# A change to a kernel

A Trainium2 kernel in raw Bass for eight cores. Each change is traced through the code before it is run; then its result is given, and at the end why.

## The inputs

From the reference program:

~~~python
kernel_name = 'mk_xattn_ffn_d1_seqx_r2_94c7ef'
~~~

The reference program's inputs, by name, type and shape, before any split over the cores:

~~~text
x: float32 [16, 224, 512]
ctx_1024: float32 [16, 750, 512]
mask_BxS2_ik0: int32 [16, 750]
L0_xattn_Wq: float32 [512, 512]
L0_xattn_bq: float32 [512]
L0_xattn_Wk: float32 [512, 512]
L0_xattn_bk: float32 [512]
L0_xattn_Wv: float32 [512, 512]
L0_xattn_bv: float32 [512]
L0_xattn_Wo: float32 [512, 512]
L0_xattn_bo: float32 [512]
L0_ffn_w_gate: float32 [2048, 512]
L0_ffn_w_up: float32 [2048, 512]
L0_ffn_w_down: float32 [512, 2048]
~~~

## The kernel

This version passes the check below. Parts that the changes do not touch are left out, as marked.

~~~python
from contextlib import ExitStack, contextmanager
import concourse.bass as bass
from concourse import mybir
ALU = mybir.AluOpType
ACT = mybir.ActivationFunctionType
AX = mybir.AxisListType
F32 = mybir.dt.float32
F32R = mybir.dt.float32r
# ... lines 9 to 14 stand in the diff
B = BATCH // CORES
NH, HD = 16, 32
INNER = 2048
KC, IC = H // P, INNER // P
TOK = B * SQ
QT = SQ // 2
TILES = TOK // QT
WIN = 192
CH = WIN // 2
KEYS = B * WIN
STARTS = [SK - WIN, SK - 2 * WIN, SK - 3 * WIN, 0]
OVERLAP = 4 * WIN - SK
NWIN = len(STARTS)
UH = NH // 2
UNITS = B * NH // UH
PAIRS = UH // 2
VC = HD + 1
VP = 3 * VC
ROWS = 3 * HD
AUG = ROWS + 3
FULL = 256
QPAD, KPAD = FULL - SQ, FULL - WIN
QW = UH * SQ + QPAD
SCALE = HD ** -0.5
MASKED = -(2.0 ** 100)
MAGIC = 12582912.0
EPS = 1e-5
NBLK = INNER // 512
FREE = INNER * H // P
CHUNKS = 4
CF = FREE // CHUNKS
PRODUCTS = ((0, 0), (0, 1), (1, 0))
FFN_WEIGHTS = ("gate", "up", "down")
HALF = INNER // 2
LATE_ROOM = 2 * (2 * KC * (H + TOK) + 2 * QW) + 4 * NH * VP
LATE = IC * H + 2 * INNER + 2 * 2 * 512 + 2 * INNER + IC * QT + 2 * 2 * H + 2 * 2 * 2 * KC * QT
EARLY_ROOM = 2 * 2 * QW
EARLY = 2 * 2 * 2 * KC * QT + 2 * H + 2 * H + 2 * KC * QT
def at_least(eng, sem, value):
    if value > 0:
        eng.wait_ge(sem, value)
@contextmanager
def phase_semaphores(nc, tag):
    with ExitStack() as ctx:
        yield lambda name: ctx.enter_context(nc.semaphore(tag + name))
@contextmanager
def cleared_semaphores(nc, tag):
    taken = []
    def sem(name):
        taken.append(nc.alloc_semaphore(name=tag + name))
        return taken[-1]
    yield sem
    nc.all_engine_barrier()
    nc.clear_and_free_semaphores(taken)
    nc.all_engine_barrier()
class Ternary:
    def __init__(self, nc, c, d, ctx):
        sem = lambda n: ctx.enter_context(nc.semaphore("t_" + n))
# ... lines 73 to 79 stand in the diff
            sp.wait_ge(self.done[k], m)
        rows = self.d[FFN_WEIGHTS[m]].rearrange("(a p) n -> p a n", p=P)
        a = rows.shape[1] // CHUNKS
        sp.dma_start(self.c["raw"][:, k * CF:(k + 1) * CF].rearrange("p (a n) -> p a n", a=a),
                     rows[:, k * a:(k + 1) * a]).then_inc(self.loaded[k], 16)
    def magnitude(self, act, m, k, junk):
        at_least(act, self.summed, CHUNKS * m + k)
        act.wait_ge(self.loaded[k], 16 * (m + 1))
        self.nc.scalar.activation(junk, self.c["raw"][:, k * CF:(k + 1) * CF], ACT.Abs,
                                  accum_out=self.c["part"][:, m, k:k + 1]).then_inc(self.summed, 1)
    def total(self, pe, m, out):
        pe.wait_ge(self.summed, CHUNKS * (m + 1))
        self.nc.tensor.matmul(out, self.c["ones"][:], self.c["part"][:, m, :], start=True, stop=True,
                              skip_group_check=True).then_inc(self.totalled, 1)
    def mean(self, dve, m, tot):
        c, nc = self.c, self.nc
        dve.wait_ge(self.totalled, m + 1)
        nc.vector.tensor_reduce(c["wsum"][:, m:m + 1], tot, AX.X, ALU.add).then_inc(self.mean_chain, 1)
        dve.wait_ge(self.mean_chain, 2 * m + 1)
        nc.vector.tensor_scalar(c["wmean"][:, m:m + 1], c["wsum"][:, m:m + 1], 1.0 / (INNER * H), 1e-5,
                                ALU.mult, ALU.max).then_inc(self.mean_chain, 1)
        dve.wait_ge(self.mean_chain, 2 * m + 2)
        nc.vector.reciprocal(c["winv"][:, m:m + 1], c["wmean"][:, m:m + 1]).then_inc(self.inverted, 1)
    def scale(self, eng, ops, m, k):
# ... lines 104 to 122 stand in the diff
        for k in range(CHUNKS):
            pe.wait_ge(self.done[k], m + 1)
    def chunk(self, m, k):
        return self.flat(m)[:, k * CF:(k + 1) * CF]
    def flat(self, m):
        return self.c[FFN_WEIGHTS[m]][:].rearrange("p a n -> p (a n)")
class Split:
    def __init__(self, nc, sem, name, raw, parts):
        self.nc, self.raw, self.parts = nc, raw, parts
        self.loaded, self.hi, self.lo = sem(name + "_loaded"), sem(name + "_hi"), sem(name + "_lo")
    def load(self, sp, src):
        sp.dma_start(self.raw, src.rearrange("(c p) n -> p c n", p=P)).then_inc(self.loaded, 16)
    def high(self, act):
        act.wait_ge(self.loaded, 16)
        self.nc.scalar.activation(self.parts[:, 0], self.raw, ACT.Copy).then_inc(self.hi, 1)
    def low(self, eng, ops, k=slice(None)):
        eng.wait_ge(self.hi, 1)
        ops.tensor_tensor(self.parts[:, 1, k], self.raw[:, k], self.parts[:, 0, k].bitcast(F32), ALU.subtract).then_inc(self.lo, 1)
class KeysValues:
    def __init__(self, nc, c, d, sem, room, tag, w, out, pK, pV, general=False):
        sb = lambda n, s, t: room.enter_context(nc.sbuf_tensor(tag + n, s, t))
        self.nc, self.c, self.d, self.w, self.out, self.pK, self.pV = nc, c, d, w, out, pK, pV
        flat = lambda t: t.rearrange("p (c n) -> p c n", c=KC)
        self.general = general
        if general:
            self.ctx = sb("ctx", [P, 2, KC, KEYS], F32R)
            self.wk = self.wv = c["wo"]
            raw = c["up"][:].rearrange("p c n -> p (c n)").bitcast(F32)
            raw_k = raw_v = flat(raw[:, 0:KC * H])
            raw_ctx = flat(raw[:, KC * H:KC * (H + KEYS)])
            staged = [t[0:CH].rearrange("k a t -> k (a t)")[:, 0:H].bitcast(F32) for t in out]
        else:
            self.wk, self.wv = sb("wk", [P, 2, KC, H], F32R)[:], sb("wv", [P, 2, KC, H], F32R)[:]
            self.ctx = sb("ctx", [P, 2, KC, KEYS], F32R)
            raw_k, raw_v = (flat(c["raw"][:, k * CF:(k + 1) * CF]) for k in (1, 2))
# ... lines 158 to 200 left out
    def high_keys(self, act, m, stored=None, before=0):
# ... lines 202 to 204 left out
        self.nc.scalar.activation(self.out[m][:, 0, 0:KEYS], self.pK[m][:, 0:KEYS], ACT.Identity,
                                  bias=self.c["bias"][:, KC + m:KC + m + 1]).then_inc(self.k_hi, 1)
    def low_keys(self, dve, m):
        dve.wait_ge(self.k_hi, m + 1)
        self.nc.vector.scalar_tensor_tensor(out=self.out[m][:, 1, 0:KEYS], in0=self.pK[m][:, 0:KEYS],
                                            scalar=self.c["bias"][:, KC + m:KC + m + 1],
                                            in1=self.out[m][:, 0, 0:KEYS].bitcast(F32),
                                            op0=ALU.add, op1=ALU.subtract).then_inc(self.k_lo, 1)
# ... lines 213 to 218 left out
        for sem, value in others:
# ... lines 220 to 228 left out
    def masked_values(self, act, j):
# ... lines 230 to 233 left out
        self.nc.scalar.activation(self.v32[j % 2], self.pV[j % 2][0:CH, :], ACT.Copy,
                                  scale=self.c["mask_col"][:, self.w, j % 2, j // 2:j // 2 + 1]).then_inc(self.v_taken, 1)
# ... lines 236 to 242 left out
    def middle_part(self, act, j):
        act.wait_ge(self.v_rest, j + 1)
        self.nc.scalar.activation(self.part(j, 1), self.heads(self.v1f[j % 2]), ACT.Copy).then_inc(self.v_mid, 1)
# ... lines 246 to 271 left out
class Projection:
    def __init__(self, nc, c, d, ctx, tern, room, spare):
        sb = lambda n, s, t: room.enter_context(nc.sbuf_tensor("j_" + n, s, t))
        sem = lambda n: ctx.enter_context(nc.semaphore("j_" + n))
        self.nc, self.c, self.d, self.tern = nc, c, d, tern
# ... lines 277 to 290 left out
        chunk = lambda k: c["raw"][:, k * CF:(k + 1) * CF].rearrange("p (c n) -> p c n", c=KC)
# ... lines 292 to 316 left out
    def next_loads(self, sp):
# ... lines 318 to 321 left out
        sp.dma_start(self.c["bias"][:], d["bias"]).then_inc(self.small_loaded, 16)
# ... lines 323 to 370 left out
    def pool_constants(self, pool):
# ... lines 372 to 378 left out
        nc.gpsimd.memset(c["unmagic"][:], -MAGIC).then_inc(self.ident_ready, 1)
# ... lines 380 to 415 left out
    def dve_start(self, dve):
# ... lines 417 to 425 left out
        nc.vector.tensor_scalar(self.veps[:], self.mv[:, :, 1], EPS, None, ALU.add).then_inc(self.veps_ready, 1)
# ... lines 427 to 429 left out
        for j in range(TILES):
            nc.vector.tensor_scalar(self.xt(j), self.xt(j), self.mv[:, j, 0:1], self.rstd[:, j:j + 1],
                                    ALU.subtract, ALU.mult).then_inc(self.normed, 1)
# ... lines 433 to 438 left out
    def low_queries(self, dve, m):
        dve.wait_ge(self.q_hi, m + 1)
        self.nc.vector.scalar_tensor_tensor(out=self.out[m][:, 1, :], in0=self.pQ[m][:, 0:TOK], scalar=self.c["bias"][:, m:m + 1],
                                            in1=self.out[m][:, 0, :].bitcast(F32), op0=ALU.add, op1=ALU.subtract).then_inc(self.q_lo, 1)
    def masks(self, dve):
# ... lines 444 to 453 left out
        nc.vector.tensor_scalar(self.mbias, self.mask_w, -MASKED, MASKED, ALU.mult, ALU.add).then_inc(self.mask_chain, 1)
# ... lines 455 to 471 left out
    def parts_of_bv(self, dve):
        dve.wait_ge(self.bv_hi, 1)
        self.nc.vector.scalar_tensor_tensor(out=self.c["minus_bv"][:], in0=self.bv_high[:].bitcast(F32), scalar=self.c["ident"][0:2, 1:2],
                                            in1=self.bv_rows, op0=ALU.mult, op1=ALU.subtract).then_inc(self.bv_lo, 1)
# ... lines 476 to 479 left out
    def act_start(self, act):
        nc, c = self.nc, self.c
        self.s_wq.high(act)
        for j in range(TILES):
            act.wait_ge(self.turned, j + 1)
            nc.scalar.activation(c["xT"][:, 0, :, j * QT:(j + 1) * QT], self.turned_x(j), ACT.Copy).then_inc(self.hi_ready, 1)
# ... lines 486 to 488 left out
    def high_queries(self, act, m):
        act.wait_ge(self.q_ready, m + 1)
        self.nc.scalar.activation(self.out[m][:, 0, :], self.pQ[m][:, 0:TOK], ACT.Identity,
                                  bias=self.c["bias"][:, m:m + 1]).then_inc(self.q_hi, 1)
    def act_rest(self, act):
        nc, kv, tern = self.nc, self.kv, self.tern
# ... lines 495 to 500 left out
        nc.scalar.activation(self.bv_high[:], self.bv_rows, ACT.Copy).then_inc(self.bv_hi, 1)
# ... lines 502 to 544 left out
        pe.wait_ge(self.mask_col_done, 1)
        pe.wait_ge(self.bv_lo, 1)
        for j in range(4):
            kv.pe_values(pe, j)
def flag_phase(nc, p):
    with nc.Block() as block:
        @block.sync
        def _(sp):
            p.first_loads(sp)
        @block.gpsimd
        def _(pool):
            p.pool_constants(pool)
        @block.vector
        def _(dve):
            p.dve_flag(dve)
        @block.scalar
        def _(act):
            p.act_count(act)
def projection_phase(nc, p):
    tern = p.tern
    with nc.Block() as block:
        @block.sync
        def _(sp):
            p.next_loads(sp)
            p.rest_loads(sp)
            p.last_loads(sp)
            for k in range(CHUNKS):
                tern.load(sp, 1, k)
            for t in p.q_loaded:
                sp.wait_ge(t, 16 * 3)
            for t in p.kv.k_loaded:
                sp.wait_ge(t, 16 * 4)
        @block.gpsimd
# ... lines 578 to 596 stand in the diff
            p.pe_rest(pe)
            tern.total(pe, 0, p.pM[:, 0:CHUNKS])
def place(n):
    return n % 2, n // 2
class Ffn:
    CA, CB = 7, 8
    def __init__(self, nc, c, d, tern, ctx, tile):
        sem = lambda n: ctx.enter_context(nc.semaphore("m_" + n))
        self.nc, self.c, self.d, self.tern, self.att = nc, c, d, tern, None
        tile("down", [P, IC, H], BF16)
        self.h = tile("h", [QT, INNER], F32)
        self.sl = [tile(f"sl{i}", [QT, 512], F32) for i in range(2)]
        self.hq = [tile(f"hq{i}", [QT, INNER], BF16) for i in range(2)]
        self.hqT = tile("hqT", [P, IC, QT], BF16)
        self.y = [tile(f"y{i}", [QT, H], F32) for i in range(2)]
        self.oT = [None, None] + [tile(f"oT{t}", [P, 2, KC, QT], F32R) for t in (2, 3)]
        tile("rest_of_late_room", [P, LATE_ROOM - LATE], BF16)
        self.oT[0:2] = [tile(f"oT{t}", [P, 2, KC, QT], F32R) for t in (0, 1)]
        self.xn = tile("xn", [QT, H], F32)
        self.xq = [tile(f"xq{i}", [QT, H], BF16) for i in range(2)]
        self.xqT = [tile(f"xqT{i}", [P, KC, QT], BF16) for i in range(2)]
        tile("rest_of_early_room", [P, EARLY_ROOM - EARLY], BF16)
        self.x1_all = tile("x1", [QT, TILES * H], F32)
        self.x1 = [self.x1_all[:, t * H:(t + 1) * H] for t in range(TILES)]
        self.unused = tile("unused", [QT, 1], F32)
        self.stats, self.mv = tile("stats", [QT, 6], F32), tile("mv", [QT, 2], F32)
        self.veps, self.rstd = tile("veps", [QT, 1], F32), tile("rstd", [QT, 1], F32)
        self.amax, self.clip, self.qs = tile("amax", [QT, 1], F32), tile("clip", [QT, 1], F32), tile("qs", [QT, 2], F32)
        self.gu, self.dq = ([tile(f"{n}{t}", [QT, k], F32) for t in range(TILES)] for n, k in (("gu", 2), ("dq", 1)))
        self.hmax, self.hclip, self.hs = tile("hmax", [QT, NBLK + 1], F32), tile("hclip", [QT, 1], F32), tile("hs", [QT, 2], F32)
        bank = c["bank"]
        self.pT, self.pX, self.pG, self.pU, self.pD = bank[0], bank[1], bank[2:4], bank[4:6], bank[7]
        self.pH, self.pH0, self.pH1 = (bank[i].bitcast(BF16).rearrange("p (k t) -> p k t", t=P) for i in (6, 0, 1))
# ... lines 630 to 658 left out
    def biased(self, pool, t):
        pool.wait_ge(self.bo_loaded, 16)
        pool.wait_ge(self.x_loaded[t], 16)
        self.nc.gpsimd.tensor_tensor(self.x1[t], self.x1[t], self.c["bo"][0:QT, :], ALU.add).then_inc(self.x_biased, 1)
# ... lines 663 to 745 left out
    def high_o(self, act, t):
        act.wait_ge(self.o_turned, t + 1)
        self.nc.scalar.activation(self.oT[t][:, 0], self.turned_o, ACT.Copy).then_inc(self.o_hi, 1)
    def place_x(self, act, t):
        act.wait_ge(self.xq_turned, t + 1)
        at_least(act, self.gu_ready, NBLK * (t - 1))
        self.nc.scalar.activation(self.xqT[t % 2][:], self.turned_x, ACT.Copy).then_inc(self.xq_placed, 1)
    def silu(self, act, t, n):
        act.wait_ge(self.gu_ready, NBLK * t + n + 1)
        at_least(act, self.h_ready, NBLK * t + n - 1)
        self.nc.scalar.activation(self.sl[n % 2][:], self.pG[n % 2][0:QT, :], ACT.Silu, scale=self.gu[t][:, 0:1]).then_inc(self.sl_ready, 1)
    def place_h(self, act, t, g):
# ... lines 758 to 760 left out
        self.nc.scalar.activation(self.hqT[:, 8 * g:8 * g + 8, :], self.hidden_bank(t, g)[:, :, 0:QT], ACT.Copy).then_inc(self.h_placed, 1)
    def place_first(self, act):
        act.wait_ge(self.h_turned, 2 * TILES - 1)
        act.wait_ge(self.d_ready, TILES - 1)
        self.nc.scalar.activation(self.hqT[:, 0:4, :], self.pH[:, 0:4, 0:QT], ACT.Copy).then_inc(self.h_placed, 1)
# ... lines 766 to 769 left out
    def scale_h(self, act, t, g):
        act.wait_ge(self.chain_b, self.CB * t + self.CB)
        half = self.h[:, g * HALF:(g + 1) * HALF]
        self.nc.scalar.activation(half, half, ACT.Copy, scale=self.hs[:, 1:2], bias=MAGIC).then_inc(self.h_scaled[g], 1)
# ... lines 774 to 776 left out
    def residual(self, dve, t):
        dve.wait_ge(self.a_ready, t + 1)
        dve.wait_ge(self.x_biased, t + 1)
        self.nc.vector.tensor_tensor(self.x1[t], self.pX[0:QT, :], self.x1[t], ALU.add).then_inc(self.x1_ready, 1)
    def moments(self, dve, t):
# ... lines 782 to 786 left out
        self.nc.vector.tensor_scalar(self.veps[:], self.mv[:, 1:2], EPS, None, ALU.add).then_inc(self.veps_ready, 1)
    def scaled(self, dve, t):
        dve.wait_ge(self.rstd_ready, t + 1)
        self.nc.vector.tensor_scalar(self.xn[:], self.x1[t], self.mv[:, 0:1], self.rstd[:], ALU.subtract, ALU.mult).then_inc(self.chain_a, 1)
        dve.wait_ge(self.chain_a, self.CA * t + 2)
        self.nc.vector.tensor_reduce(self.amax[:], self.xn[:], AX.X, ALU.max, apply_absolute_value=True).then_inc(self.chain_a, 1)
    def quantised(self, dve, t):
        dve.wait_ge(self.tern.mean_chain, 4)
        dve.wait_ge(self.chain_a, self.CA * t + 3)
        self.nc.vector.tensor_scalar(self.clip[:], self.amax[:], 1e-5, None, ALU.max).then_inc(self.chain_a, 1)
        dve.wait_ge(self.chain_a, self.CA * t + 4)
        self.nc.vector.reciprocal(self.qs[:, 0:1], self.clip[:]).then_inc(self.chain_a, 1)
        self.nc.vector.tensor_scalar(self.gu[t][:], self.c["wmean"][0:QT, 0:2], self.clip[:], 1.0 / 127.0, ALU.mult, ALU.mult).then_inc(self.chain_a, 1)
        dve.wait_ge(self.chain_a, self.CA * t + 6)
        self.nc.vector.tensor_scalar(self.qs[:, 1:2], self.qs[:, 0:1], 127.0, None, ALU.mult).then_inc(self.chain_a, 1)
        dve.wait_ge(self.chain_a, self.CA * t + 7)
        self.nc.vector.tensor_scalar(self.xn[:], self.xn[:], self.qs[:, 1:2], MAGIC, ALU.mult, ALU.add).then_inc(self.xq_scaled, 1)
        dve.wait_ge(self.xq_scaled, t + 1)
        at_least(dve, self.xq_turned, t - 1)
        self.nc.vector.tensor_scalar(self.xq[t % 2][:], self.xn[:], -MAGIC, 127.0, ALU.add, ALU.min).then_inc(self.xq_ready, 1)
    def gated(self, dve, t, n):
# ... lines 808 to 810 left out
        self.nc.vector.tensor_tensor(self.h[:, n * 512:(n + 1) * 512], self.sl[n % 2][:], self.pU[n % 2][0:QT, :], ALU.mult).then_inc(self.h_ready, 1)
# ... lines 812 to 815 left out
    def hidden_scale(self, dve, t):
        done = self.CB * t + NBLK
        dve.wait_ge(self.tern.mean_chain, 6)
        dve.wait_ge(self.chain_b, done)
        self.nc.vector.tensor_reduce(self.hmax[:, NBLK:NBLK + 1], self.hmax[:, 0:NBLK], AX.X, ALU.max).then_inc(self.chain_b, 1)
        dve.wait_ge(self.chain_b, done + 1)
        self.nc.vector.tensor_scalar(self.hclip[:], self.hmax[:, NBLK:NBLK + 1], self.gu[t][:, 1:2], 1e-5, ALU.mult, ALU.max).then_inc(self.chain_b, 1)
        dve.wait_ge(self.chain_b, done + 2)
        self.nc.vector.reciprocal(self.hs[:, 0:1], self.hclip[:]).then_inc(self.chain_b, 1)
        self.nc.vector.tensor_scalar(self.dq[t][:], self.hclip[:], self.c["wmean"][0:QT, 2:3], 1.0 / 127.0, ALU.mult, ALU.mult).then_inc(self.dq_ready, 1)
        dve.wait_ge(self.chain_b, done + 3)
        self.nc.vector.tensor_scalar(self.hs[:, 1:2], self.hs[:, 0:1], self.gu[t][:, 1:2], 127.0, ALU.mult, ALU.mult).then_inc(self.chain_b, 1)
    def quantised_h(self, dve, t, g):
# ... lines 829 to 831 left out
        self.nc.vector.tensor_scalar(self.hq[t % 2][:, at], self.h[:, at], -MAGIC, 127.0, ALU.add, ALU.min).then_inc(self.hq_ready, 1)
    def result(self, dve, t):
# ... lines 834 to 836 left out
        self.nc.vector.scalar_tensor_tensor(out=self.y[t % 2][:], in0=self.pD[0:QT, :], scalar=self.dq[t][:], in1=self.x1[t],
                                       op0=ALU.mult, op1=ALU.add).then_inc(self.y_ready, 1)
    def result_last(self, dve, g):
# ... lines 840 to 845 left out
        self.nc.vector.scalar_tensor_tensor(out=self.y[t % 2][:, at], in0=out[0:QT, 0:H // 2], scalar=self.dq[t][:], in1=self.x1[t][:, at],
                                            op0=ALU.mult, op1=ALU.add).then_inc(self.y_ready, 1)
# ... lines 848 to 857 left out
    def scale_last(self, pool):
        pool.wait_ge(self.chain_b, self.CB * TILES)
        half = self.h[:, HALF:]
        self.nc.gpsimd.tensor_scalar(half, half, self.hs[:, 1:2], MAGIC, ALU.mult, ALU.add).then_inc(self.h_scaled[1], 1)
    def pool_main(self, pool):
        for k in range(CHUNKS):
            self.tern.scale(pool, self.nc.gpsimd, 2, k)
# ... lines 865 to 868 left out
    def pe_early(self, pe, i, p):
        if i == 5:
            (self.turn_o, self.project)[p % 2](pe, p // 2)
        if (i, p) == (6, 1):
            pe.wait_ge(self.x1_ready, 2)
            self.tern.total(pe, 2, self.pX[:, 0:CHUNKS])
# ... lines 875 to 907 left out
    def act_main(self, act):
        tern = self.tern
# ... lines 910 to 912 left out
        tern.signs(act, 2, 0)
        self.silu(act, 0, 2)
        self.place_x(act, 1)
        tern.signs(act, 2, 1)
        self.silu(act, 0, 3)
        tern.signs(act, 2, 2)
        self.scale_h(act, 0, 0)
        for t in range(1, TILES):
# ... lines 921 to 926 left out
            if t == 1:
                tern.signs(act, 2, 3)
# ... lines 929 to 937 left out
    def dve_early(self, dve, i, p):
# ... lines 939 to 944 left out
        if (i, p) == (5, 3):
            self.scaled(dve, 0)
# ... lines 947 to 949 left out
        if (i, p) == (6, 1):
            self.moments(dve, 1)
            self.tern.mean(dve, 2, self.pX[:, 0:CHUNKS])
        if (i, p) == (6, 3):
            self.scaled(dve, 1)
    def dve_main(self, dve):
        for t in range(TILES):
            self.gated(dve, t, 0)
            if t == 0:
                self.quantised(dve, 1)
            else:
                self.quantised_h(dve, t - 1, 1)
            self.gated(dve, t, 1)
            if t < 2:
                self.low_o(dve, t + 2)
            self.largest(dve, t, 0)
            self.largest(dve, t, 1)
            if t in (1, 2):
                self.quantised(dve, t + 1)
            if t > 1:
                self.result(dve, t - 2)
            self.gated(dve, t, 2)
            self.largest(dve, t, 2)
            if t < 2:
                self.residual(dve, t + 2)
                self.moments(dve, t + 2)
            self.gated(dve, t, 3)
            self.largest(dve, t, 3)
            self.hidden_scale(dve, t)
            if t < 2:
                self.scaled(dve, t + 2)
            if t == TILES - 1:
                self.result(dve, t - 1)
            self.quantised_h(dve, t, 0)
        self.quantised_h(dve, TILES - 1, 1)
        self.place_second(dve)
        for g in range(2):
            self.result_last(dve, g)
FAST, MAXIMA, WEIGHTS = range(3)
LOADED = {1: ((1, 0), (1, 1), (1, 2), (1, 3)), 3: ((2, 0), (2, 1), (2, 2), (2, 3))}
# ... lines 990 to 999 stand in the diff
    HELD32, HELD = 2, 4 if fast else 3
    tern = proj.tern if fast else None
    with ExitStack() as ctx:
        sb = lambda n, s, t: ctx.enter_context(nc.sbuf_tensor(tag + n, s, t))
        sem = ctx.enter_context(phase_semaphores(nc, tag) if fast else cleared_semaphores(nc, tag))
        mx = [sb(f"mx{i}", [QT, 2, UH], F32) for i in range(UNITS)]
        pS = c["bank"][0:2]
        sums = pS[0][:, 504:504 + CHUNKS]
        nm = [sb(f"nm{i}", [UH, 2, SQ], F32R) for i in range(2)]
        p32 = [sb(f"p32_{i}", [CH, 2, 2 * SQ], F32) for i in range(HELD32)]
        phi = [sb(f"phi{i}", [CH, 2, 2 * SQ], FP16) for i in range(HELD)]
        plo = [sb(f"plo{i}", [CH, 2, 2 * SQ], FP16) for i in range(HELD)]
        junk = sb("junk", [P, CF], BF16) if fast else None
        ou = [sb(f"ou{i}", [QT, 2 * UH, VC], F32) for i in range(2)]
        rs = [sb(f"rs{i}", [QT, 2 * UH], F32) for i in range(2)]
        pE = [c["banks"][0:CH, 2 * i + 2:2 * i + 4, :] for i in range(2)]
        pO = [c["bank"][6 + i][0:QT, 0:4 * VP].rearrange("q (g x) -> q g x", x=VP) for i in range(2)]
        s_ready, max_done, chain = sem("s_ready"), sem("max_done"), sem("chain")
        rows_turned, row_high, rows_split = sem("rows_turned"), sem("row_high"), sem("rows_split")
        rows_loaded = [sem(f"rows_loaded{n}") for n in range(UNITS)]
        e_ready, p_ready, hi_ready, lo_ready = sem("e_ready"), sem("p_ready"), sem("hi_ready"), sem("lo_ready")
        o_ready, o_taken, inverted, normed, acc_kept = sem("o_ready"), sem("o_taken"), sem("inverted"), sem("normed"), sem("acc_kept")
        if fast:
            ffn.att = {"rows_split": rows_split, "normed": normed, "p_ready": p_ready, "o_taken": o_taken}
        block = ctx.enter_context(nc.Block())
        def score_banks(n):
            return pS + c["bank"][6:8] if fast and n < 2 else pS
        def row_of(n, q):
            return score_banks(n)[q + (2 if fast and n == 0 else 0)][0:UH, 2 * WIN:2 * WIN + QT]
        def schedule(step):
            if fast:
                for i in range(UNITS + 3):
                    step(i, *(i - k if 0 <= i - k < UNITS else None for k in range(4)))
# ... lines 1033 to 1035 left out
        @block.sync
        def _(sp):
            def rows_in(n):
                g, b = place(n)
                sp.wait_ge(rows_split, 2 * n + 2)
                for part in range(2):
                    sp.dma_start(c["qh"][b][ROWS + 1 + part:ROWS + 2 + part, g, 0:UH * SQ].rearrange("r (h t) -> r h t", t=SQ).bitcast(F32),
                                 nm[n % 2][:, part, :].bitcast(F32)).then_inc(rows_loaded[n], 16)
            if fast:
                proj.next_loads(sp)
                proj.rest_loads(sp)
            if weights:
                for n in range(UNITS):
                    rows_in(n)
                    if fast and n == 0:
                        proj.last_loads(sp)
                        sp.wait_ge(proj.mask_chain, 4)
                        sp.wait_ge(proj.bv_lo, 1)
                        ffn.load(sp)
                    if fast:
                        for m, k in LOADED.get(n, ()):
                            tern.load(sp, m, k)
                for n in range(UNITS):
                    sp.wait_ge(rows_loaded[n], 32)
            if fast:
                ffn.store(sp)
        @block.gpsimd
        def _(pool):
            def low_parts(n, p):
                k = PAIRS * n + p
                pool.wait_ge(hi_ready, k + 1)
                at_least(pool, o_ready, k - HELD + 1)
                nc.gpsimd.tensor_tensor(plo[k % HELD][:], p32[k % HELD32][:], phi[k % HELD][:], ALU.subtract).then_inc(lo_ready, 1)
            def step(i, now, last, before, old):
# ... lines 1070 to 1077 stand in the diff
                proj.pool_start(pool)
                proj.pool_rest(pool)
            if weights:
                schedule(step)
            if fast:
                ffn.pool_main(pool)
        @block.scalar
        def _(act):
            def exponentials(n, p):
                k = PAIRS * n + p
                act.wait_ge(e_ready, k + 1)
                at_least(act, lo_ready, k - HELD32 + 1)
                nc.scalar.activation(p32[k % HELD32][:], pE[k % 2][:, :, 0:2 * SQ], ACT.Exp, scale=SCALE).then_inc(p_ready, 1)
                act.wait_ge(p_ready, k + 1)
                at_least(act, o_ready, k - HELD + 1)
                nc.scalar.activation(phi[k % HELD][:], p32[k % HELD32][:], ACT.Copy).then_inc(hi_ready, 1)
            def step(i, now, last, before, old):
                for p in range(PAIRS):
# ... lines 1096 to 1103 stand in the diff
                        ffn.act_early(act, i, p)
            if fast:
                proj.act_start(act)
                proj.act_rest(act)
                act.wait_ge(tern.summed, CHUNKS)
                act.wait_ge(proj.kv.v_split, 4)
            if weights:
                schedule(step)
            if fast:
                ffn.act_main(act)
        @block.tensor
        def _(pe):
            def scores(n, h, last):
                g, b = place(n)
                out = score_banks(n)
                if fast and h == 0:
                    proj.operands_ready(pe, n)
                if fast and n == 0 and h == 2:
                    pe.wait_ge(proj.kv.v_taken, 4)
                at_least(pe, max_done, UH * n + h - len(out) + 1)
                if fast and n == 1 and h in (2, 3):
                    pe.wait_ge(rows_split, h - 1)
                if fast and n > 1 and h in (4, 5):
                    pe.wait_ge(rows_split, 2 * (n - 1) + h - 3)
                for q in range(2):
                    at = h * KEYS + b * WIN
                    ins = nc.tensor.matmul(out[h % len(out)][0:QT, q * WIN:q * WIN + FULL],
                                           c["qh"][b][0:ROWS + 1, g, h * SQ + q * QT:h * SQ + (q + 1) * QT],
                                           c["kh"][g][0:ROWS + 1, at:at + FULL], start=True, stop=True, skip_group_check=True)
                if last is not None:
                    pe.wait_ge(max_done, UH * n + h % 2 + 1)
                    ins = rows(last, h % 2)
                ins.then_inc(s_ready, 1)
# ... lines 1137 to 1208 left out
        @block.vector
        def _(dve):
# ... lines 1211 to 1234 left out
            def take(n, p):
                dve.wait_ge(o_ready, PAIRS * n + p + 1)
                nc.vector.tensor_reduce(ou[n % 2][:, 4 * p:4 * p + 4, :], pO[p % 2][:].rearrange("q g (t x) -> q g x t", t=3),
                                        AX.X, ALU.add).then_inc(o_taken, 1)
            def scaled(n, total, factor_of):
                g, b = place(n)
                for q in range(2):
                    grouped = total.rearrange("q (h a) x -> q a h x", a=2)[:, q, :, 1:VC]
                    factor = factor_of.rearrange("q (h a) -> q a h", a=2)[:, q, :].rearrange("q (h o) -> q h o", o=1)
                    ins = nc.vector.tensor_tensor(c["o"][:, 2 * b + q, g * UH * HD:(g + 1) * UH * HD].rearrange("q (h x) -> q h x", x=HD),
                                                  grouped, factor.to_broadcast([QT, UH, HD]), ALU.mult)
                ins.then_inc(normed, 1)
            def normalise(n):
                dve.wait_ge(o_taken, PAIRS * n + PAIRS)
                nc.vector.reciprocal(rs[n % 2][:], ou[n % 2][:, :, 0]).then_inc(inverted, 1)
                dve.wait_ge(inverted, n + 1)
                scaled(n, ou[n % 2][:], rs[n % 2][:])
            def accumulate(n):
# ... lines 1253 to 1255 left out
                    nc.vector.tensor_copy(kept, now).then_inc(acc_kept, 1)
                else:
                    nc.vector.tensor_tensor(kept, kept, now, ALU.add).then_inc(acc_kept, 1)
                dve.wait_ge(acc_kept, n + 1)
                if w == NWIN - 1:
                    total = acc["o"][:, n, :].rearrange("q (g x) -> q g x", x=VC)
                    nc.vector.reciprocal(rs[n % 2][:], total[:, :, 0]).then_inc(inverted, 1)
                    dve.wait_ge(inverted, n + 1)
                    scaled(n, total, rs[n % 2][:])
            def fetch(n):
                nc.vector.tensor_copy(mx[n][:].rearrange("q a h -> q (a h)"), acc["mx"][:, n, :]).then_inc(max_done, UH)
            def step(i, now, last, before, old):
                if not fast and weights:
                    fetch(before)
                    split_rows(before, 0, False)
                    split_rows(before, 1, False)
                if fast and last == 0:
                    split_rows(last, 0, False)
                    split_rows(last, 1, False)
                for p in range(PAIRS):
                    if fast and (i, p) == UP_TOTALLED:
                        tern.mean(dve, 1, sums)
                    for q in range(2):
                        if now is not None:
                            if fast and q == 0 and (i, p) in TOTALLED:
                                dve.wait_ge(s_ready, UH * now + 2 * p + 1)
                                tern.mean(dve, TOTALLED[(i, p)], sums)
                            reduce(now, 2 * p + q)
                        if last and p == 1:
                            split_rows(last, q, now is None)
                    if old is not None and p < 3:
                        take(old, p + 1)
                    if old is not None and p == 2:
# ... lines 1289 to 1299 stand in the diff
                    keep(now)
                if before is not None and not fast:
                    for p in range(1, PAIRS):
                        take(before, p)
                    accumulate(before)
            if fast:
                proj.dve_start(dve)
                proj.dve_rest(dve)
            schedule(step)
            if fast:
                ffn.dve_main(dve)
def restore_wo_phase(nc, c, d, tag):
    with ExitStack() as ctx:
        raw = c["up"][:].rearrange("p c n -> p (c n)").bitcast(F32)[:, 0:KC * H].rearrange("p (c n) -> p c n", c=KC)
        sem = ctx.enter_context(cleared_semaphores(nc, tag))
        s_wo = Split(nc, sem, "s_wo", raw, c["wo"])
        block = ctx.enter_context(nc.Block())
        @block.sync
        def _(sp):
            s_wo.load(sp, d["wo"])
        @block.scalar
        def _(act):
            s_wo.high(act)
        @block.vector
        def _(dve):
            s_wo.low(dve, nc.vector)
def ternary_phase(nc, c, d, tern, tag):
    with ExitStack() as ctx:
        tot = c["bank"][0][:, 0:CHUNKS]
        junk = ctx.enter_context(nc.sbuf_tensor(tag + "junk", [P, CF], BF16))
        block = ctx.enter_context(nc.Block())
        @block.sync
        def _(sp):
            for k in range(CHUNKS):
                tern.load(sp, 2, k)
        @block.scalar
        def _(act):
            for k in range(CHUNKS):
                tern.magnitude(act, 1, k, junk[:])
# ... lines 1339 to 1353 stand in the diff
        sem = ctx.enter_context(cleared_semaphores(nc, tag))
        out = [sb(f"out{i}", [P, 2, KEYS], F32R) for i in range(KC)]
        kv = KeysValues(nc, c, d, sem, ctx, tag, w, out, c["bank"][2:6], c["bank"][6:8], general=True)
        block = ctx.enter_context(nc.Block())
        @block.sync
        def _(sp):
            kv.load_keys(sp)
            kv.load_values(sp)
            for m in range(KC):
                kv.store_keys(sp, m)
            for g in range(2):
                kv.gather_keys(sp, g, ())
            for g in range(2):
                sp.wait_ge(kv.k_loaded[g], 16 * 4)
        @block.scalar
        def _(act):
            kv.s_wk.high(act)
            kv.s_ctx.high(act)
            kv.high_wv(act)
            for m in range(KC):
                kv.high_keys(act, m)
            kv.act_values(act)
        @block.vector
        def _(dve):
            kv.s_wk.low(dve, nc.vector)
            kv.s_ctx.low(dve, nc.vector)
            for m in range(KC):
                kv.low_keys(dve, m)
            kv.dve_values(dve)
        @block.gpsimd
        def _(pool):
            kv.s_wv.low(pool, nc.gpsimd)
            kv.mark(pool)
            kv.pool_values(pool)
        @block.tensor
        def _(pe):
            for m in range(KC):
                kv.pe_keys(pe, m, kv.k_lo, 0)
            for j in range(4):
                kv.pe_values(pe, j)
def general_attention(nc, c, d, tern):
    with ExitStack() as ctx:
        acc = {"mx": ctx.enter_context(nc.sbuf_tensor("acc_mx", [QT, UNITS, 2 * UH], F32)),
               "o": ctx.enter_context(nc.sbuf_tensor("acc_o", [QT, UNITS, 2 * UH * VC], F32))}
        for mode, tag in ((MAXIMA, "gm"), (WEIGHTS, "gw")):
            for w in range(NWIN):
                if w or mode == WEIGHTS:
                    window_phase(nc, c, d, f"{tag}k{w}_", w)
                attention_phase(nc, c, d, f"{tag}{w}_", mode, acc=acc, w=w)
    restore_wo_phase(nc, c, d, "go_")
    ternary_phase(nc, c, d, tern, "g_")
def ffn_phase(nc, f):
    steps = [(i, p) for i in (4, 5, 6) for p in range(PAIRS)]
    with nc.sbuf_tensor("gf_junk", [P, CF], BF16) as junk, nc.Block() as block:
        @block.sync
        def _(sp):
            f.load(sp)
            f.store(sp)
        @block.gpsimd
        def _(pool):
            for i, p in steps:
                f.pool_early(pool, i, p)
            f.pool_main(pool)
        @block.tensor
        def _(pe):
            for i, p in steps:
                f.pe_early(pe, i, p)
            f.pe_main(pe)
        @block.scalar
        def _(act):
            for k in range(CHUNKS):
                f.tern.magnitude(act, 2, k, junk[:])
            for i, p in steps:
                f.act_early(act, i, p)
            f.act_main(act)
        @block.vector
        def _(dve):
            for i, p in steps:
                f.dve_early(dve, i, p)
            f.dve_main(dve)
def build(nc, d):
    c = {}
    with ExitStack() as ctx:
# ... lines 1437 to 1443 left out
        keep("bias", [P, 2 * KC], F32)
# ... lines 1445 to 1449 left out
        for name in ("wsum", "wmean", "winv"):
            keep(name, [P, 3], F32)
        keep("part", [P, 3, CHUNKS], F32)
        keep("wo", [P, 2, KC, H], F32R)
        keep("raw", [P, FREE], F32)
        c["banks"] = ctx.enter_context(nc.psum_tensor("banks", [P, 8, 512], F32))
        c["bank"] = [c["banks"][:, i, :] for i in range(8)]
        tern = Ternary(nc, c, d, ctx)
# ... lines 1458 to 1487 left out
def kernel(**inputs):
# ... lines 1489 to 1494 left out
    shared["bias"] = np.ascontiguousarray(np.concatenate([a["b" + n].reshape(KC, P).T for n in "qk"], axis=1))
# ... lines 1496 to 1512 left out
~~~

## The check

Each version is built for the chip and then run in the instruction-level simulator with its race detector on. The run must end, and the outputs must be finite and agree with the reference within bounds. A version can fail by a data race, a semaphore race, a deadlock, NaN or inf, wrong values, a read of memory that it has not written, or a refusal by the build. The simulator fills memory that was never written with NaN and refuses most reads of bytes that still belong to an earlier tile. The race detector takes semaphore waits and drains, with what follows from them, as order. Queue order serves between TensorE's matmuls and transposes, except in the row-tile case below; on another engine it does not order a compute instruction's write after an earlier compute instruction's read, whatever the distance. It also counts as data races, when nothing orders them, two engines on one PSUM bank and 32-partition quadrant, reads included; two matmuls from different row tiles of one tiling mode into one bank and quadrant; and two Pool instructions in which different Q7 cores both read or both write the same 16 partitions, the cores being counted from each operand's start partition. A wait on an engine's compute instruction covers its earlier compute instructions. Most reads of SBUF or PSUM bytes last written under another tensor's name are refused, padding included.

## Change 1, to the kernel above

~~~diff
--- before.py
+++ after.py
@@ -9,6 +9,7 @@
 BF16 = mybir.dt.bfloat16
 FP16 = mybir.dt.float16
 I32 = mybir.dt.int32
+I16 = mybir.dt.int16
 CORES = 8
 P = 128
 BATCH, SQ, SK, H = 16, 224, 750, 512
@@ -73,7 +74,7 @@
         self.nc, self.c, self.d = nc, c, d
         self.loaded = [sem(f"loaded{i}") for i in range(CHUNKS)]
         self.summed, self.totalled, self.mean_chain = sem("summed"), sem("totalled"), sem("mean_chain")
-        self.inverted, self.clipped = sem("inverted"), sem("clipped")
+        self.inverted, self.rounded = sem("inverted"), sem("rounded")
         self.scaled, self.done = ([sem(f"{n}{k}") for k in range(CHUNKS)] for n in ("scaled", "done"))
     def load(self, sp, m, k):
         if m:
@@ -104,19 +105,15 @@
         eng.wait_ge(self.inverted, m + 1)
         r = self.c["raw"][:, k * CF:(k + 1) * CF]
         ops.tensor_scalar(r, r, self.c["winv"][:, m:m + 1], MAGIC, ALU.mult, ALU.add).then_inc(self.scaled[k], 1)
-    def scale_act(self, act, m, k):
-        act.wait_ge(self.inverted, m + 1)
-        r = self.c["raw"][:, k * CF:(k + 1) * CF]
-        self.nc.scalar.activation(r, r, ACT.Copy, scale=self.c["winv"][:, m:m + 1], bias=MAGIC).then_inc(self.scaled[k], 1)
-    def clip(self, dve, m, k, nth):
+    def ternary(self, dve, m, k, nth):
         t = self.chunk(m, k)
-        dve.wait_ge(self.scaled[k], m + 1)
-        self.nc.vector.tensor_scalar(t, self.c["raw"][:, k * CF:(k + 1) * CF], MAGIC + 1.0, -MAGIC,
-                                     ALU.min, ALU.add).then_inc(self.clipped, 1)
-        dve.wait_ge(self.clipped, nth)
-        self.nc.vector.tensor_scalar(t, t, -1.0, None, ALU.max).then_inc(self.done[k], 1)
+        dve.wait_ge(self.inverted, m + 1)
+        self.nc.vector.tensor_scalar(t.bitcast(I16), self.c["raw"][:, k * CF:(k + 1) * CF], self.c["winv"][:, m:m + 1], 1.0,
+                                     ALU.mult, ALU.min).then_inc(self.rounded, 1)
+        dve.wait_ge(self.rounded, nth)
+        self.nc.vector.tensor_scalar(t, t.bitcast(I16), -1.0, None, ALU.max).then_inc(self.done[k], 1)
     def signs(self, act, m, k):
-        act.wait_ge(self.scaled[k], m + 1)
+        act.wait_ge(self.scaled[k], 1)
         self.nc.scalar.activation(self.chunk(m, k), self.c["raw"][:, k * CF:(k + 1) * CF], ACT.Sign,
                                   bias=self.c["unmagic"][:]).then_inc(self.done[k], 1)
     def ready(self, pe, m):
@@ -578,19 +575,17 @@
         def _(pool):
             p.pool_start(pool)
             p.pool_rest(pool)
-            for k in range(CHUNKS):
-                tern.scale(pool, nc.gpsimd, 0, k)
         @block.vector
         def _(dve):
             p.dve_start(dve)
             p.dve_rest(dve)
             tern.mean(dve, 0, p.pM[:, 0:CHUNKS])
+            for k in range(CHUNKS):
+                tern.ternary(dve, 0, k, k + 1)
         @block.scalar
         def _(act):
             p.act_start(act)
             p.act_rest(act)
-            for k in range(CHUNKS):
-                tern.signs(act, 0, k)
         @block.tensor
         def _(pe):
             p.pe_start(pe)
@@ -990,10 +985,7 @@
 SUMMED = {(2, 3): (1, 0), (3, 0): (1, 1), (3, 1): (1, 2), (3, 2): (1, 3), (4, 3): (2, 0), (5, 1): (2, 1), (5, 3): (2, 2), (6, 0): (2, 3)}
 TOTALLED = {(2, 0): 0}
 UP_TOTALLED = (4, 0)
-SCALED = {(1, 3): (0, 0), (2, 0): (0, 1)}
-SCALED_ACT = {(2, 1): (0, 2), (2, 2): (0, 3), (3, 3): (1, 1), (4, 0): (1, 3)}
-SCALED_DVE = {(4, 0): (1, 0), (4, 2): (1, 2)}
-CLIPPED = {(2, 1): (0, 0), (2, 2): (0, 1), (2, 3): (0, 2), (3, 0): (0, 3),
+TERNARY = {(2, 0): (0, 0), (2, 1): (0, 1), (2, 2): (0, 2), (2, 3): (0, 3),
            (4, 0): (1, 0), (4, 1): (1, 1), (4, 2): (1, 2), (4, 3): (1, 3)}
 def attention_phase(nc, c, d, tag, mode, proj=None, ffn=None, acc=None, w=0):
     fast, maxima, weights = mode == FAST, mode in (FAST, MAXIMA), mode in (FAST, WEIGHTS)
@@ -1070,8 +1062,6 @@
                 for p in range(PAIRS):
                     if before is not None:
                         low_parts(before, p)
-                    if fast and (i, p) in SCALED:
-                        tern.scale(pool, nc.gpsimd, *SCALED[(i, p)])
                     if fast:
                         ffn.pool_early(pool, i, p)
             if fast:
@@ -1096,8 +1086,6 @@
                     if before is not None:
                         exponentials(before, p)
                     if fast:
-                        if (i, p) in SCALED_ACT:
-                            tern.scale_act(act, *SCALED_ACT[(i, p)])
                         if (i, p) in SUMMED:
                             tern.magnitude(act, *SUMMED[(i, p)], junk[:])
                     if fast:
@@ -1289,11 +1277,9 @@
                         normalise(old)
                     if before is not None and p == 3:
                         take(before, 0)
-                    if fast and (i, p) in SCALED_DVE:
-                        tern.scale(dve, nc.vector, *SCALED_DVE[(i, p)])
-                    if fast and (i, p) in CLIPPED:
-                        m, k = CLIPPED[(i, p)]
-                        tern.clip(dve, m, k, CHUNKS * m + k + 1)
+                    if fast and (i, p) in TERNARY:
+                        m, k = TERNARY[(i, p)]
+                        tern.ternary(dve, m, k, CHUNKS * m + k + 1)
                     if fast:
                         ffn.dve_early(dve, i, p)
                 if now is not None and not fast:
@@ -1339,15 +1325,11 @@
         @block.tensor
         def _(pe):
             tern.total(pe, 1, tot)
-        @block.gpsimd
-        def _(pool):
-            for k in range(CHUNKS):
-                tern.scale(pool, nc.gpsimd, 1, k)
         @block.vector
         def _(dve):
             tern.mean(dve, 1, tot)
             for k in range(CHUNKS):
-                tern.clip(dve, 1, k, k + 1)
+                tern.ternary(dve, 1, k, CHUNKS + k + 1)
 def window_phase(nc, c, d, tag, w):
     with ExitStack() as ctx:
         sb = lambda n, s, t: ctx.enter_context(nc.sbuf_tensor(tag + n, s, t))
~~~

### Trace

1. The hunks in order.
 - `I16` is a new dtype name.
 - `Ternary.__init__`: semaphore `clipped` becomes `rounded`.
 - `scale_act` and `clip` go. `ternary` arrives with two Vector instructions per chunk: raw F32 to the bf16 chunk viewed as int16, then int16 to bf16 in place. `signs` now waits for `scaled[k]` at 1.
 - `projection_phase`: Pool `scale` and ACT `signs` for m=0 go; Vector `ternary(0, k, k + 1)` comes.
 - Tables: `SCALED`, `SCALED_ACT`, `SCALED_DVE` and `CLIPPED` go; `TERNARY` comes.
 - Fast attention: the Pool, ACT and Vector uses of those tables change.
 - `ternary_phase`: the Pool block goes, and `clip(dve, 1, k, k + 1)` becomes `ternary(dve, 1, k, CHUNKS + k + 1)`.

2. Are the operands legal? The first instruction reads `c["raw"]` in SBUF as F32, takes the `[P, 1]` F32 scalar `winv[:, m:m + 1]` and the immediate 1.0, and writes int16 to SBUF. The second reads int16 and writes bf16. Both views have 2 bytes per element, so `t.bitcast(I16)` keeps the shape and alignment. The Trainium skill's VectorE page gives FP32 internal compute with integer operands converted, exact below 2^24. Neither operand is in PSUM, so the narrow-write rule there is not touched. No bit or shift operation mixes with arithmetic.

3. Does the in-place second instruction destroy unread input? Element i is read at byte 2i and written at byte 2i. With two ports, the second half starts at the same offset for source and destination. No element lands on another's unread bytes.

4. Is the read-after-write on the same engine ordered? The first instruction ends with `.then_inc(self.rounded, 1)`, followed by `dve.wait_ge(self.rounded, nth)`.
 - Fast, m=0: k=0 at (2,0) has nth 1, and k=3 at (2,3) has nth 4.
 - Fast, m=1: `CHUNKS * m + k + 1` gives 5 to 8 at (4,0) to (4,3).
 - General: the projection phase gives 1 to 4, then `CHUNKS + k + 1` gives 5 to 8 in `ternary_phase`.
 The old general form used k+1 for m=1 because `signs` made m=0 there; the new count matches the four increments now made earlier. Only Vector increments `rounded`, one at a time, each followed by a wait for that exact total.

5. Is `winv` written before it is read? `mean` ends with the reciprocal incrementing `inverted`, and `ternary` waits for `m + 1`. In fast mode, `mean(0)` runs at (2,0) inside the q loop, before the `TERNARY` test of the same p. `UP_TOTALLED` (4,0) runs at the top of the p body, before the chunk at (4,0). Thus the value 1 or 2 is produced earlier in the same Vector stream, and no wait precedes its own producer.

6. Does `ternary` read `raw` before the load lands, now that no `scaled` wait stands there? `magnitude` waits `loaded[k] >= 16 * (m + 1)` and increments `summed`; `total` waits for `CHUNKS * (m + 1)`; `mean` waits `totalled`; `inverted` follows. For m=1 that is loaded 32, summed 8, totalled 2, inverted 2. The chain covers all four chunks, so the load is ordered.

7. Can the next load overwrite `raw` too early? `load` waits `done[k] >= m`. `done` comes from the second instruction, which waited for completion of the first, the only new reader of `raw`. ACT's magnitude read lies before `summed`, upstream of `inverted`. With raw no longer rewritten for m=0 and 1, no other in-place writer remains there. The write-after-read closes through `done`.

8. `scaled[k]` and `signs`. After the change `scale` is called only from `pool_main` with m=2, in the fast and general paths alike, so each `scaled[k]` rises to 1. `signs` is called only in `act_main` with m=2, and its wait of 1 is met by exactly that increment. The old value m+1 = 3 would have hung; it was changed along with the calls. No visible call of `signs` with m=0 survives.

9. Does `done[k]` mix increments? Vector makes the first two, and ACT's `signs` the third. The third needs scaled, inverted 3 and loaded 48, and that load waits for `done[k] >= 2`. The three are in a chain, so `ready(pe, m)` cannot be met out of turn.

10. Deadlock in fast mode? After rows_in(1), SP issues loads (1,0) to (1,3), needing done[0..3] at 1, given at Vector (2,0) to (2,3). Those steps need only inverted 1, from (2,0). ACT's magnitude(1,0) at (2,3) needs load (1,0), hence only Vector (2,0). The last m=0 chunk now ends at (2,3) instead of (3,0), earlier for SP. After rows_in(3), loads (2,k) need done 2 from (4,0) to (4,3), the old places. ACT's magnitude(2,0) at (4,3) needs Vector (4,0). Vector at (4,0) needs the m=1 total, whose magnitudes end at ACT (3,2). No cycle appears. The ACT and Pool waits removed only shorten those streams.

11. General phase: in the projection phase, SP's `load(1, k)` needs done[k] at 1, now from Vector after `mean(0)`, which needs `tern.total` at the end of PE. That path does not wait on the load. `ternary_phase` loads m=2 after done 2. Dropping its Pool block leaves no consumer without a producer; `restore_wo_phase` likewise has none.

12. Was the old `scaled` wait also guarding the destination bytes? `gate` and `up` might serve as staging in `Projection`, whose allocation lines are left out. In the general path `up` is staging, but `restore_wo_phase` reads it in an earlier block. For fast mode the chain in step 6 still passes ACT, and ACT waited `proj.kv.v_split` at 4 before the schedule, while magnitude (0,k) lies earlier; the printed lines name no Pool reader of `gate`. The question cannot be carried further from the printed lines.

13. Are the values the same? The old form rounded x = w·winv by adding MAGIC, then clipped to ±1. The new form takes min(x, 1), converts to int16, and applies max with -1. With x = 0.7, rounding to nearest gives 1; x = -3.4 gives -3, then -1; x = 0.3 gives 0. Magnitudes are far below 32767 for weights over their mean. Equality needs the float-to-int16 conversion to round to nearest; truncation would turn 0.7 into 0 and give wrong values. The Trainium skill does not say which it is. Apart from that, integers -1, 0, 1 are exact in bf16.

14. Weighing: counts, chains and load protection close. The riskiest new access is the int16 write followed by the in-place bf16 rewrite; `dve.wait_ge(self.rounded, nth)` closes its order. The remaining exposure is the conversion's rounding, and secondarily an unseen user of the `gate` bytes. A pass is forecast, with wrong values the most likely alternative.

Verdict before the run: it passes the check (chance of passing: 72 in 100).

### Result

The version passed the check. It also gave the right result on a Trainium2 chip.

## Why change 1 passed

A near version deadlocked:

~~~text
DeadlockException: Deadlock detected!
simulate(): machine quiescent with 13 timeline(s) still parked — deadlock:
  Core 0: DVE waits for an instruction of its own.
  The program has branches, so an instruction said to be still to come may never run.
  Core 0: DVE is stuck at I-1938 (TensorScalarPtr, kernel.py:111): t_inverted (Sem107) is 0 and must be >= 1. DVE I-1947 (Reciprocal, kernel.py:103) would add 1, but comes 5 instructions after this wait, on the same engine; 5 more instructions would add to it.
[cut]
~~~

From that version to this one:

~~~diff
--- before.py
+++ after.py
@@ -114,5 +114,5 @@
         self.nc.vector.tensor_scalar(t, t.bitcast(I16), -1.0, None, ALU.max).then_inc(self.done[k], 1)
     def signs(self, act, m, k):
-        act.wait_ge(self.scaled[k], m + 1)
+        act.wait_ge(self.scaled[k], 1)
         self.nc.scalar.activation(self.chunk(m, k), self.c["raw"][:, k * CF:(k + 1) * CF], ACT.Sign,
                                   bias=self.c["unmagic"][:]).then_inc(self.done[k], 1)
@@ -576,6 +576,4 @@
             p.pool_start(pool)
             p.pool_rest(pool)
-            for k in range(CHUNKS):
-                tern.scale(pool, nc.gpsimd, 0, k)
         @block.vector
         def _(dve):
@@ -583,10 +581,10 @@
             p.dve_rest(dve)
             tern.mean(dve, 0, p.pM[:, 0:CHUNKS])
+            for k in range(CHUNKS):
+                tern.ternary(dve, 0, k, k + 1)
         @block.scalar
         def _(act):
             p.act_start(act)
             p.act_rest(act)
-            for k in range(CHUNKS):
-                tern.signs(act, 0, k)
         @block.tensor
         def _(pe):
@@ -988,6 +986,6 @@
 TOTALLED = {(2, 0): 0}
 UP_TOTALLED = (4, 0)
-TERNARY = {(1, 3): (0, 0), (2, 0): (0, 1), (2, 1): (0, 2), (2, 2): (0, 3),
-           (3, 3): (1, 0), (4, 0): (1, 1), (4, 1): (1, 2), (4, 2): (1, 3)}
+TERNARY = {(2, 0): (0, 0), (2, 1): (0, 1), (2, 2): (0, 2), (2, 3): (0, 3),
+           (4, 0): (1, 0), (4, 1): (1, 1), (4, 2): (1, 2), (4, 3): (1, 3)}
 def attention_phase(nc, c, d, tag, mode, proj=None, ffn=None, acc=None, w=0):
     fast, maxima, weights = mode == FAST, mode in (FAST, MAXIMA), mode in (FAST, WEIGHTS)
@@ -1332,5 +1330,5 @@
             tern.mean(dve, 1, tot)
             for k in range(CHUNKS):
-                tern.ternary(dve, 1, k, k + 1)
+                tern.ternary(dve, 1, k, CHUNKS + k + 1)
 def window_phase(nc, c, d, tag, w):
     with ExitStack() as ctx:
~~~

The easiest place to break was the position of each `TERNARY` entry relative to the mean it needs. In `ternary` the first instruction follows `dve.wait_ge(self.inverted, m + 1)`, and only Vector raises `inverted`, through the reciprocal in `mean`. The code therefore decides: within one Vector stream, a wait cannot stand before its own producer.

`mean(0)` is issued at `TOTALLED = {(2, 0): 0}`, inside the q loop, ahead of the `TERNARY` test of the same p. `mean(1)` is issued at `UP_TOTALLED = (4, 0)`, at the top of the p body. The passing table begins m=0 at (2, 0) and m=1 at (4, 0).

The near version began m=0 at (1, 3). Its message names the pair: DVE stuck at I-1938 with `t_inverted` 0, needing 1, while the Reciprocal I-1947 comes later on the same engine. Its (3, 3) entry for m=1 stands before (4, 0) too, so it would likely stop the same way (not run).

That version's `signs` wait of m + 1 = 3 would also have hung, since `scaled[k]` reaches only 1 on the fast path and 2 on the general one (not run).

The load stays ordered without the `scaled` wait: `inverted` follows `summed` at `CHUNKS * (m + 1)`, and each `magnitude` waited for its load. Rewrites are held by `done[k]`.

The trace in hindsight. The forecast was right. Step 5 decided it, by placing each mean before the first chunk that needs it.

Step 10 is false in "hence only Vector (2,0)". SP issues `load(1, 0)` after `rows_in(1)`, which waits for `rows_split` at 2 * 1 + 2 = 4, and Vector's `split_rows` for unit 1 stands at (2, 1). Vector reaches (2, 1) without ACT's magnitude at (2, 3), so no cycle follows. Its "Those steps need only inverted 1" is too narrow as well: at (2, 3) `take(before, 0)` waits for `o_ready` in front of the `TERNARY` test, and ACT issues that unit's first `exponentials` at (2, 0), ahead of its magnitude.

Step 12 rested on left-out allocation lines. Step 13 left the int16 rounding open. The pass and the right result on the chip settle that it serves these inputs on both, though exact ties are not isolated.

To carry over. When work moves onto the engine that also produces the value it waits for, compare each schedule entry's position with its producer's position in that engine's program order, and recount every semaphore total whose earlier increments were moved or removed.
